# A change to a kernel

A Trainium2 kernel in raw Bass. Each change is traced through the code before it is run; then its result is given, and at the end why.

## The inputs

The reference program's inputs, by name, type and shape:

~~~text
x: float32 [12500, 256]
src: int32 [200000]
dst: int32 [200000]
L0_gnn_eps: float32 [1]
L0_gnn_W1: float32 [256, 512]
L0_gnn_b1: float32 [512]
L0_gnn_W2: float32 [512, 256]
L0_gnn_b2: float32 [256]
L0_gnn_gamma: float32 [256]
L0_gnn_beta: float32 [256]
L0_ffn_gate_w: float32 [256, 8]
L0_ffn_gate_b: float32 [8]
L0_ffn_w1: float32 [8, 256, 1024]
L0_ffn_b1: float32 [8, 1024]
L0_ffn_w2: float32 [8, 1024, 256]
L0_ffn_b2: float32 [8, 256]
~~~

## The kernel

This version passes the check below. Parts that the changes do not touch are left out, as marked.

~~~python
import math
from contextlib import ExitStack
from dataclasses import dataclass
import numpy as np
import concourse.bass as bass
from concourse import mybir
ALU = mybir.AluOpType
ACT = mybir.ActivationFunctionType
AX = mybir.AxisListType
RMAX = bass.bass_isa.ReduceOp.max
F32 = mybir.dt.float32
F16 = mybir.dt.float16
I32 = mybir.dt.int32
P = 128
N = 12500
D = 256
NE = 200000
NX = 8
F = 1024
CAP = -(-5 * N // (4 * NX))
DK = D // P
H1 = 2 * D
H1C = H1 // P
FC = F // P
QT = 4
QN = QT * P
# ... lines 27 to 38 left out
HT = FIRST[NU]
# ... lines 40 to 47 left out
HG = _group
SINGLE = 40 * RG
NG = -(-(ET - HT) // GT)
NIT = -(-NG // RG)
EP = HT + NG * GT
PT = 4
NP = EP // PT
# ... lines 55 to 60 left out
SLOTS = QN * -(-CAP // QN)
SG = SLOTS // QN
ROW = D + 12
R5 = 5
X_SCALE, W_SCALE, MID_SCALE = 2.0 ** 10, 2.0 ** 8, 2.0 ** 4
# ... lines 66 to 71 left out
TILES, MIXED = {}, {}
# ... lines 73 to 98 left out
def walk(engine, stages, count, ring):
    def step(s):
        for stage, lag in stages:
            if 0 <= s - lag < count:
                stage(s - lag, (s - lag) % ring, (s - lag) // ring)
    for s in range(ring):
        step(s)
    with engine.Fori(1, count // ring - 1) as it:
        for j in range(ring):
            for stage, lag in stages:
                stage(it * ring + j - lag, (j - lag) % ring, it if j >= lag else it - 1)
    for s in range(count - ring, count + max(lag for _, lag in stages)):
        step(s)
def wait_count(engine, sem, value, register, step=1):
    if isinstance(value, int):
        engine.wait_ge(sem, value)
    else:
        engine.wait_ge(sem, register)
        engine.reg_add(register, register, step)
def counter(engine, name, start):
    register = engine.alloc_register(name)
    engine.reg_mov(register, start)
    return register
def at(q, n=1):
    return bass.ds(q * n, n)
def kernel_program(nc, x, src, dst, src_tail, dst_tail, eps, W1, b1, W2, b2, gamma, beta, gate_w, gate_b,
                   w1, xb1, w2, xb2, out):
    table = nc.dram_tensor("table", (P, NB, 2 * D), F16, kind="Internal").ap()
# ... lines 127 to 129 left out
    with ExitStack() as whole:
# ... lines 131 to 139 left out
        with ExitStack() as gnn:
# ... lines 141 to 146 left out
            with ExitStack() as edges:
                def lend(name, shape, dt):
                    return edges.enter_context(nc.sbuf_tensor(name, shape, dt))
                words, cols = halves.lend(I32, NG), halves.lend(I32, HG)
# ... lines 151 to 161 left out
                b1s = lend("b1s", [P, H1C], F32)
                b2s = lend("b2s", [P, DK], F32)
                with ExitStack() as signals:
                    norm = stage_norm(nc, signals, x, src, dst, src_tail, dst_tail, eps, b1, b2, gamma, beta, table,
# ... lines 166 to 223 left out
def stage_norm(nc, signals, x, src, dst, src_tail, dst_tail, eps, b1, b2, gamma, beta, table, rows_of, targets,
               ident, epsc, nodes, plan, halves, w1f, w2f, W1s, W2s, b1s, b2s, gam, bet):
    with ExitStack() as ctx:
        def sb(name, shape, dt):
            return ctx.enter_context(nc.sbuf_tensor(name, shape, dt))
        def sem(name):
            return signals.enter_context(nc.semaphore(name))
# ... lines 231 to 243 left out
        ends = sb("n_ends", [P, 2 * NP + 2 * HT], F32)
# ... lines 245 to 256 left out
        high = block[:, 0, 0:HT]
# ... lines 258 to 267 left out
        s_pad, s_src, s_dst, s_w, s_eps = sem("n_pad"), sem("n_src"), sem("n_dst"), sem("n_w"), sem("n_eps_in")
# ... lines 269 to 275 left out
        def norm_sync(sp):
            def load(q, j, rnd):
# ... lines 278 to 288 left out
            sp.dma_start(epsb[:, :], eps.unsqueeze(0).broadcast_to((P, 1))).then_inc(s_eps, 16)
# ... lines 290 to 314 left out
        def norm_gpsimd(pool):
# ... lines 316 to 332 left out
            nc.gpsimd.affine_select(out=ident[:, :], in_=ident[:, :], compare_op=ALU.not_equal, fill=1.0,
                                    base=0, pattern=[[-1, P]], channel_multiplier=1).then_inc(s_id, 1)
            pool.wait_ge(s_ends, 1)
            nc.gpsimd.partition_all_reduce(most[:, :], ends[:, :], P, RMAX).then_inc(s_most, 1)
            pool.wait_ge(s_self, 1)
            pool.wait_ge(s_id, 2)
        def norm_scalar(act):
            with nc.allow_non_contiguous_dma(reason="small vectors"):
                for tile, vector in ((b1s, b1), (b2s, b2), (gam, gamma), (bet, beta)):
                    act.dma_start(tile[:, :], vector.rearrange("(c p) -> p c", p=P)).then_inc(s_w, 16)
            def std(q, j, rnd):
                act.wait_ge(s_var, q + 1)
                nc.scalar.activation(sd[:, j, :], mv[:, j, :, 1], ACT.Sqrt, scale=1.0 / X_SCALE**2,
                                     bias=epsl[:, 0:1]).then_inc(s_std, 1)
            def parts(q, j, rnd):
                act.wait_ge(s_rst, q * 2 + 2)
                for t in range(QT):
                    ins = nc.scalar.activation(nodes[:, at(q), t * D:(t + 1) * D].rearrange("p a d -> p (a d)"),
                                               xin[:, j, t, :], ACT.Identity,
                                               bias=off[:, j, t:t + 1], scale=rsl[:, j, t:t + 1])
# ... lines 353 to 356 left out
                nc.scalar.activation(pair[:, j, :, 0:D], quad_rows(q), ACT.Identity).then_inc(s_hi, 1)
# ... lines 358 to 360 left out
            act.wait_ge(s_w, 64)
        def norm_vector(dve):
# ... lines 363 to 367 left out
            def then(ins):
                link[0] += 1
                ins.then_inc(s_rng, 1)
                dve.wait_ge(s_rng, link[0])
# ... lines 372 to 386 left out
            def norm(q, j, rnd):
                dve.wait_ge(s_std, q + 1)
                nc.vector.reciprocal(rsl[:, j, :], sd[:, j, :]).then_inc(s_rst, 1)
# ... lines 390 to 392 left out
            def low(q, j, rnd):
# ... lines 394 to 398 left out
            def extremes():
# ... lines 400 to 409 left out
                dve.sem_inc(s_ends, 1)
            def sources():
# ... lines 412 to 419 left out
                dve.sem_inc(s_rows, 1)
# ... lines 421 to 493 left out
            def columns():
# ... lines 495 to 514 left out
            dve.sem_inc(s_plan, 1)
        return Norm(norm_sync, norm_gpsimd, norm_scalar, norm_vector, s_tab, s_kept, s_lo, s_self, s_plan, s_id)
def stage_edges(nc, norm, halves, table, rows_of, targets, buf, ident, nodes, plan, stats, w1f, w2f, W1, W2, W1s, W2s, b1s,
                b2s):
    with ExitStack() as ctx:
        def sb(name, shape, dt):
            return ctx.enter_context(nc.sbuf_tensor(name, shape, dt))
        def psum(name, shape, dt):
            return ctx.enter_context(nc.psum_tensor(name, shape, dt))
        def sem(name):
            return ctx.enter_context(nc.semaphore(name))
        OR = 6
        BANKS = 4
# ... lines 528 to 545 left out
        some = sb("e_some", [P, 2, PT], I32)
# ... lines 547 to 549 left out
        product = tally[:, BANKS - 1, :]
        up = psum("e_up", [P, 2, QN], F32)
        s_w = sem("e_w")
# ... lines 553 to 557 left out
        s_hrow, s_turn, s_hT, s_up, s_mid, s_down, s_h2 = (
# ... lines 559 to 579 left out
        def tiles_at(n, r):
            tiles = TILES.get(n, ())
# ... lines 582 to 594 left out
        with nc.Block() as block:
            @block.sync
            def _(sp):
# ... lines 598 to 603 left out
                sp.wait_ge(norm.s_plan, 1)
                with sp.If(general_rounds(sp) > 0):
                    with sp.Fori(0, general_rounds(sp)) as g:
                        sp.wait_ge(s_pfree, g + 1)
                        sp.dma_start(some[:, 0, :], rows_of[:, at(g, PT)]).then_inc(s_pin, 16)
                        sp.dma_start(some[:, 1, :], targets[:, at(g, PT)]).then_inc(s_pin, 16)
# ... lines 610 to 630 left out
            def _(pool):
                norm.gpsimd(pool)
                pool.wait_ge(norm.s_kept, 32)
# ... lines 634 to 643 left out
                pool.wait_ge(norm.s_plan, 1)
                with pool.If(general_rounds(pool) > 0):
                    with pool.Fori(0, general_rounds(pool)):
                        pool.wait_ge(s_pin, pinned)
                        pool.reg_add(pinned, pinned, 32)
                        for t in range(PT):
                            pool.indirect_dma_start(
                                some_rows[:, t, :], None, table.rearrange("p h d -> (p h) d"),
                                bass.IndirectOffsetOnAxis(ap=some[:, 0, t:t + 1], axis=0)).then_inc(s_pgot, 16)
# ... lines 653 to 675 left out
            def _(pe):
                turn = counter(pe, "turn", 1)
                pe.sem_inc(s_pfree, 1)
                pe.wait_ge(s_init, 1)
                pe.wait_ge(norm.s_plan, 1)
                pe.wait_ge(norm.s_id, 2)
                with pe.If(general_rounds(pe) > 0):
                    with pe.Fori(0, general_rounds(pe)) as g:
                        first, end_ = block_range(pe, pe.value_load(ranges_of[0:1, at(g)], min_val=0, max_val=1 << 14))
                        pe.wait_ge(s_pgot, g * (16 * PT) + 16 * PT)
                        with pe.Fori(first, end_):
                            pe.wait_ge(s_phot, turn)
                            pe.wait_ge(s_padd, turn)
# ... lines 689 to 695 left out
                        pe.wait_ge(s_psum, pe.snap(pe.snap(turn) - 1))
                        pe.sem_inc(s_pfree, 1)
                    pe.reg_mov(turn, 1)
                pe.sem_inc(s_tile, OR)
                pe.sem_inc(s_used, 2)
# ... lines 701 to 712 left out
                def gathered(n, r):
# ... lines 714 to 717 left out
                    with pe.Fori(0, left):
                        place = pe.snap(turn) % 2
                        pe.wait_ge(s_hot, turn)
                        pe.wait_ge(s_add, turn)
# ... lines 722 to 728 left out
                    pe.wait_ge(s_sum, turn)
                    pe.sem_inc(s_free, 1)
# ... lines 731 to 745 left out
                def quad(q, width=QN):
# ... lines 747 to 768 left out
                    ins.then_inc(s_down, 1)
                pe.reg_mov(turn, SINGLE + 1)
                pe.wait_ge(s_w, 32)
# ... lines 772 to 785 left out
            def _(act):
                norm.scalar(act)
                act.wait_ge(norm.s_lo, NQ)
                act.wait_ge(norm.s_self, 1)
                for q in range(OWN):
                    nc.scalar.activation(nodes[:, q, :], nodes[:, q, :], ACT.Identity,
                                         scale=plan.selfs[:, 0:1]).then_inc(s_own, 1)
                def blank(u):
# ... lines 794 to 798 left out
                    for i in range(COUNT_ZEROS):
                        a, b = i * ZR * ROW, min((i + 1) * ZR * ROW, HI * CW // 2)
                        nc.scalar.activation(all_counts[:, a:b], zero[:, 0:b - a], ACT.Identity).then_inc(s_blank, 1)
                def quad(q, width=QN):
                    k = ORDER.index(q)
                    act.wait_ge(s_turn, k + 1)
                    nc.scalar.activation(hT[:, :, 0:width], up[:, :, 0:width], ACT.Identity).then_inc(s_hT, 1)
                    for c in range(H1C):
                        act.wait_ge(s_up, k * H1C + (c + 1))
                        nc.scalar.activation(mid[:, c, 0:width], up[:, c % 2, 0:width], ACT.Relu,
                                             bias=b1s[:, c:c + 1]).then_inc(s_mid, 1)
                    act.wait_ge(s_down, k + 1)
                    for c in range(DK):
                        nc.scalar.activation(nodes[:, q, c * QN:c * QN + width], up[:, c, 0:width], ACT.Identity,
                                             bias=b2s[:, c:c + 1]).then_inc(s_h2, 1)
                act.wait_ge(norm.s_plan, 1)
                act.dma_start(W1s[:, :, :], W1.rearrange("(k p) f -> p k f", p=P)).then_inc(s_w, 16)
                act.dma_start(W2s[:, :, :], W2.rearrange("(k p) f -> p k f", p=P)).then_inc(s_w, 16)
# ... lines 817 to 825 left out
            def _(dve):
                norm.vector(dve)
                turn = counter(dve, "turn", 1)
# ... lines 829 to 834 left out
                dve.wait_ge(norm.s_kept, 32)
                dve.wait_ge(s_own, OWN)
                dve.wait_ge(s_own2, NQ - OWN)
                def one_hot(rows, number, place, tiles, s_made):
                    nc.vector.tensor_scalar(rel[:, place, 0:tiles], rows, plan.base[:, block_no(number)], None,
                                            ALU.subtract).then_inc(s_made, 1)
                    dve.wait_ge(s_made, turn)
# ... lines 842 to 845 left out
                def add_sums(place, number):
                    row = blocks_of[:, block_no(number), :].rearrange("p a d -> p (a d)")
                    return nc.vector.scalar_tensor_tensor(out=row, in0=sums[:, place, 0:D], scalar=1.0 / X_SCALE,
                                                          in1=row, op0=ALU.mult, op1=ALU.add)
                dve.sem_inc(s_padd, 1)
                with dve.If(general_rounds(dve) > 0):
                    with dve.Fori(0, general_rounds(dve)) as g:
                        first, end_ = block_range(dve, dve.value_load(ranges_of[0:1, at(g)], min_val=0, max_val=1 << 14))
                        dve.wait_ge(s_pin, g * 32 + 32)
                        nc.vector.tensor_copy(somef[:, :], some[:, 1, :]).then_inc(s_flush, 1)
                        dve.wait_ge(s_flush, g + 1)
                        with dve.Fori(first, end_) as number:
                            one_hot(somef[:, :], dve.snap(number), 0, PT, s_prel).then_inc(s_phot, 1)
                            dve.wait_ge(s_psum, turn)
                            dve.wait_ge(s_padd, turn)
                            add_sums(0, dve.snap(number)).then_inc(s_padd, 1)
                            dve.reg_add(turn, turn, 1)
                    dve.wait_ge(s_padd, turn)
# ... lines 864 to 866 left out
                dve.sem_inc(s_sum, 1)
                dve.sem_inc(s_add, 1)
# ... lines 869 to 871 left out
                def add_window(place, group):
                    for b, mask in ((0, plan.above), (1, plan.below)):
                        row = blocks_of[:, block_no(dve.snap(dve.snap(last) + b)), :].rearrange("p a d -> p (a d)")
# ... lines 875 to 893 left out
                def gathered(n, r):
# ... lines 895 to 898 left out
                    with dve.Fori(0, windows) as window:
# ... lines 900 to 903 left out
                        dve.wait_ge(s_rel, turn)
# ... lines 905 to 908 left out
                        dve.wait_ge(s_sum, turn)
                        dve.wait_ge(s_add, turn)
# ... lines 911 to 914 left out
                def then(ins):
                    flushed[0] += 1
                    ins.then_inc(s_spread, 1)
                    dve.wait_ge(s_spread, flushed[0])
                def one_hots(t):
# ... lines 920 to 922 left out
                    nc.vector.tensor_scalar(tall[:, t % OR, KEY:OH], plan.iota[:, 0:P], plan.low[:, t:t + 1], None,
                                            ALU.is_equal).then_inc(s_tall, 1)
# ... lines 925 to 948 left out
                def spread(u, turns):
# ... lines 950 to 952 left out
                    for half in range(2):
                        for b, mask in ((0, plan.upper), (1, plan.lower)):
                            row = blocks_of[:, block_no(dve.snap(first + b)), :].rearrange("p a d -> p (a d)")
# ... lines 956 to 984 left out
                dve.wait_ge(s_sum, turn)
                dve.wait_ge(s_add, turn)
# ... lines 987 to 1006 left out
def stage_route(nc, signals, x, gate_w, gate_b, buf, out, ident, epsc, nodes, stats, gam, bet, w1, xb1, w2, w1f, w2f,
                b1f, halves):
    with ExitStack() as ctx:
        def sb(name, shape, dt):
            return ctx.enter_context(nc.sbuf_tensor(name, shape, dt))
        def psum(name, shape, dt):
            return ctx.enter_context(nc.psum_tensor(name, shape, dt))
        def sem(name):
            return signals.enter_context(nc.semaphore(name))
# ... lines 1016 to 1018 left out
        scale = sb("r_scale", [P, DK], F32)
# ... lines 1020 to 1030 left out
        row = sb("r_row", [P, R5, QT, ROW], F32)
# ... lines 1032 to 1050 left out
        tiles = sb("r_tiles", [1, 2, NX], I32)
# ... lines 1052 to 1061 left out
        s_w, s_whi, s_split, s_tiles = sem("r_w"), sem("x_whi"), sem("x_split"), sem("x_tiles_s")
# ... lines 1063 to 1071 left out
        def route_sync(sp):
            sp.dma_start(gw[:, :, :], gate_w.rearrange("(k p) e -> p k e", p=P)).then_inc(s_gw, 16)
            sp.dma_start(gb[:, :], gate_b.unsqueeze(0).broadcast_to((P, NX))).then_inc(s_gw, 16)
            load_expert(sp, nc, w1, xb1, w2, w1f, w2f, b1f, 0, s_w)
            def load(q, j, rnd):
# ... lines 1077 to 1084 left out
            def store(q, j, rnd):
                sp.wait_ge(s_x2, q + 1)
                if isinstance(q, int) and q == NQ - 1:
                    sp.dma_start(out[q * QN:q * QN + P, :], row[:, j, 0, 0:D]).then_inc(s_out[j], 16)
                    sp.dma_start(out[q * QN + P:N, :], row[0:N - q * QN - P, j, 1, 0:D]).then_inc(s_out[j], 16)
                else:
                    sp.dma_start(out[at(q, QN), :].rearrange("(t p) d -> p t d", p=P),
                                 row[:, j, :, 0:D]).then_inc(s_out[j], 16)
# ... lines 1093 to 1097 left out
        def route_gpsimd(pool):
            nc.gpsimd.memset(row[:, :, :, D + 3:D + 4], 0.0).then_inc(s_rows, 1)
# ... lines 1100 to 1106 left out
            nc.gpsimd.affine_select(out=tri[:, :], in_=ones[:, :], compare_op=ALU.is_ge, fill=0.0,
                                    base=0, pattern=[[1, P]], channel_multiplier=-1).then_inc(s_tri, 1)
            bound = pool.to_reg(NX * SLOTS - 1)
            def scatter(q, j):
# ... lines 1111 to 1118 left out
        def route_tensor(pe):
            def turn(q, j, rnd):
# ... lines 1121 to 1147 left out
            def counts(q, j, rnd):
# ... lines 1149 to 1154 left out
                for t in range(QT - 1):
                    ins = nc.tensor.matmul(count[:, t + 1:QT, :], ones[:, :],
                                           hot[:, t, :].unsqueeze(1).broadcast_to((P, QT - 1 - t, NX)),
# ... lines 1158 to 1161 left out
            walk(pe, [(turn, 1), (counts, 4), (gate, 3), (turn_back, 2)], NQ, R5)
            pe.wait_ge(s_slot, NQ)
            nc.tensor.matmul(count[:, 0, :], ones[:, :], seen[:, NQ % R5, :], start=True, stop=True).then_inc(s_count, 1)
        def route_scalar(act):
            act.wait_ge(s_bn, 1)
            nc.scalar.activation(bns[:, :], bnv[:, :, 1], ACT.Sqrt, bias=epsc[:, 0:1]).then_inc(s_bnsd, 1)
            act.wait_ge(s_gw, 32)
            nc.scalar.activation(gwh[:, :, :], gw[:, :, :], ACT.Identity, scale=W_SCALE).then_inc(s_gwh, 1)
            act.wait_ge(s_bn, 2)
            def norm(q, j, rnd):
                if not (isinstance(q, int) and q == 0):
                    act.wait_ge(s_turn, q)
                for k in range(DK):
                    ins = nc.scalar.activation(
                        hbn[:, k, :], nodes[:, at(q), k * QN:(k + 1) * QN].rearrange("p a b -> p (a b)"),
                        ACT.Identity, bias=shift[:, k:k + 1], scale=scale[:, k:k + 1])
                ins.then_inc(s_hbn, 1)
            def rows(q, j, rnd):
# ... lines 1180 to 1182 left out
                for t in range(QT):
                    ins = nc.scalar.activation(xn[:, t, :], row[:, j, t, 0:D], ACT.Identity,
                                               bias=row[:, j, t, D + 1:D + 2], scale=row[:, j, t, D:D + 1])
                ins.then_inc(s_xn, 1)
            def std(q, j, rnd):
                act.wait_ge(s_var, q + 1)
                nc.scalar.activation(sd[:, j, :], mv[:, j, :, 1], ACT.Sqrt, bias=epsc[:, 0:1]).then_inc(s_std, 1)
            def columns(q, j, rnd):
# ... lines 1191 to 1193 left out
                nc.scalar.activation(xTh[:, :, :], back[:, :, :], ACT.Identity, scale=X_SCALE).then_inc(s_xT, 1)
            walk(act, [(columns, 3), (rows, 2), (norm, 0), (std, 1)], NQ, R5)
            act.wait_ge(s_w, 48)
            nc.scalar.activation(halves.w1h[:, 0, :, :], w1f[:, :, :], ACT.Identity, scale=W_SCALE)
            nc.scalar.activation(halves.w2h[:, 0, :, :], w2f[:, :, :], ACT.Identity, scale=W_SCALE).then_inc(s_whi, 1)
        def route_vector(dve):
# ... lines 1200 to 1203 left out
            nc.vector.reciprocal(bnr[:, :], bns[:, :]).then_inc(s_node, 1)
            dve.wait_ge(s_node, 1)
            nc.vector.tensor_tensor(scale[:, :], bnr[:, :], gam[:, :], ALU.mult).then_inc(s_node, 1)
            dve.wait_ge(s_node, 2)
            nc.vector.tensor_tensor(ms[:, :], bnv[:, :, 0], scale[:, :], ALU.mult).then_inc(s_node, 1)
# ... lines 1209 to 1211 left out
            nc.vector.scalar_tensor_tensor(out=gwl[:, :, :], in0=gw[:, :, :], scalar=W_SCALE, in1=gwh[:, :, :],
# ... lines 1213 to 1215 left out
            nc.vector.tensor_scalar(pad[:, :], node1[:, :], float(N), SKIP, ALU.is_gt,
# ... lines 1217 to 1222 left out
            stat_seen = counter(dve, "r_stat_seen", R5)
            def add(q, j, rnd):
# ... lines 1225 to 1232 left out
                nc.vector.tensor_tensor(row[:, j, :, 0:D], turned[:, :, :], xin[:, j, :, :],
                                        ALU.add).then_inc(s_x2, 1)
                dve.wait_ge(s_x2, q + 1)
                for t in range(QT):
                    ins = nc.vector.bn_stats(st[:, j, t, :], row[:, j, t, 0:D])
# ... lines 1238 to 1242 left out
            def low_columns(q, j, rnd):
# ... lines 1244 to 1247 left out
            def norm(q, j, rnd):
                dve.wait_ge(s_std, q + 1)
                nc.vector.reciprocal(row[:, j, :, D], sd[:, j, :]).then_inc(s_rstd, 1)
                dve.wait_ge(s_rstd, q * 2 + 1)
                nc.vector.scalar_tensor_tensor(out=row[:, j, :, D + 1], in0=mv[:, j, :, 0], scalar=-1.0,
                                               in1=row[:, j, :, D], op0=ALU.mult, op1=ALU.mult
# ... lines 1254 to 1265 left out
            def route(q, j, rnd):
# ... lines 1267 to 1269 left out
                picked(q, 1, nc.vector.scalar_tensor_tensor(
                    out=lg[:, :, :], in0=logit[:, :, :], scalar=1.0 / (X_SCALE * W_SCALE),
                    in1=gb[:, :].unsqueeze(1).broadcast_to((P, QT, NX)), op0=ALU.mult, op1=ALU.add))
# ... lines 1273 to 1282 left out
                picked(q, 3, nc.vector.tensor_tensor(row[:, j, :, D + 4:ROW], lg[:, :, :],
                                                     mx[:, :].unsqueeze(2).broadcast_to((P, QT, NX)), ALU.subtract))
# ... lines 1285 to 1289 left out
                picked(q, 4, nc.vector.scalar_tensor_tensor(
                    out=cand[:, :, :], in0=row[:, j, :, D + 4:ROW], scalar=0.0,
                    in1=rev[:, :].unsqueeze(1).broadcast_to((P, QT, NX)), op0=ALU.is_ge, op1=ALU.mult))
                if before:
                    placed(p, 4, nc.vector.tensor_scalar(over[:, :], pos[:, :], float(CAP), SKIP, ALU.is_gt, ALU.mult))
# ... lines 1295 to 1301 left out
                picked(q, 6, nc.vector.tensor_tensor(hot[:, :, :], rev[:, :].unsqueeze(1).broadcast_to((P, QT, NX)),
                                                     best[:, :].unsqueeze(2).broadcast_to((P, QT, NX)),
                                                     ALU.is_equal))
                if before:
                    placed(p, 6, nc.vector.tensor_scalar(row[:, i, :, D + 2], node1[:, at(p, QT)], 1.0, None, ALU.mult))
# ... lines 1307 to 1314 left out
            def last_slots(p, i):
# ... lines 1316 to 1323 left out
                placed(p, 4, nc.vector.tensor_scalar(over[:, :], pos[:, :], float(CAP), SKIP, ALU.is_gt, ALU.mult))
                placed(p, 4)
                placed(p, 5, nc.vector.tensor_tensor(slot2[:, :], slot[:, :], over[:, :], ALU.add))
                placed(p, 6, nc.vector.tensor_scalar(row[:, i, :, D + 2], node1[:, at(p, QT)], 1.0, None, ALU.mult))
# ... lines 1328 to 1330 left out
            walk(dve, [(low_columns, 3), (add, 1), (route, 3), (norm, 1)], NQ, R5)
            last_slots(NQ - 1, (NQ - 1) % R5)
            dve.wait_ge(s_count, NQ + 1)
            nc.vector.tensor_scalar(tiles[:, 0, :], count[0:1, 0, :], float(CAP), float(P - 1), ALU.min,
                                    ALU.add).then_inc(s_tiles, 1)
            dve.wait_ge(s_tiles, 1)
            nc.vector.tensor_scalar(tiles[:, 1, :], tiles[:, 0, :], 7, None, ALU.arith_shift_right).then_inc(s_tiles, 1)
            dve.wait_ge(s_tiles, 2)
            nc.vector.scalar_tensor_tensor(out=halves.words[:, :], in0=tiles[:, 1, 1:NX:2], scalar=32.0,
                                           in1=tiles[:, 1, 0:NX:2], op0=ALU.mult, op1=ALU.add).then_inc(s_tiles, 1)
            dve.wait_ge(s_whi, 1)
            nc.vector.tensor_scalar(halves.b1[:, 0, :], b1f[:, :], MID_SCALE, None, ALU.mult)
            nc.vector.scalar_tensor_tensor(out=halves.w1l[:, 0, :, :], in0=w1f[:, :, :], scalar=W_SCALE,
                                           in1=halves.w1h[:, 0, :, :], op0=ALU.mult, op1=ALU.subtract)
            nc.vector.scalar_tensor_tensor(out=halves.w2l[:, 0, :, :], in0=w2f[:, :, :], scalar=W_SCALE,
# ... lines 1346 to 1348 left out
def stage_experts(nc, route, buf, w1, xb1, w2, xb2, out, ident, w1f, w2f, b1f, halves):
    with ExitStack() as ctx:
        def sb(name, shape, dt):
            return ctx.enter_context(nc.sbuf_tensor(name, shape, dt))
        def psum(name, shape, dt):
            return ctx.enter_context(nc.psum_tensor(name, shape, dt))
        def sem(name):
            return ctx.enter_context(nc.semaphore(name))
        NS = NX * SG
        R8 = 2 * SG
# ... lines 1359 to 1364 stand in the diff
        xn = sb("x_xn", [P, QT, D], F32)
        xTh = sb("x_xTh", [P, 2, DK, QN], F16)
        xTl = sb("x_xTl", [P, 2, DK, QN], F16)
        midf = sb("x_midf", [P, MB, QN], F32)
        midh = sb("x_midh", [P, 2, FC, QN], F16)
        midl = sb("x_midl", [P, 2, FC, QN], F16)
        ex = sb("x_ex", [P, QT, NX], F32)
        tot = sb("x_tot", [P, QT], F32)
# ... lines 1373 to 1386 stand in the diff
        s_row = [sem(f"x_row{j}") for j in range(RW)]
        s_scat = [sem(f"x_scat{j}") for j in range(RW)]
        s_w, s_whi, s_split, s_tiles = sem("x_w"), route.s_whi, route.s_split, route.s_tiles
        s_xn, s_turn, s_xT, s_xlo, s_up, s_mid, s_mlo, s_down, s_exp, s_meta, s_yv, s_res = (
            sem("x_xn_s"), sem("x_turn"), sem("x_xT_s"), sem("x_xlo"), sem("x_up_s"), sem("x_mid_s"), sem("x_mlo"),
            sem("x_down_s"), sem("x_exp"), sem("x_meta"), sem("x_yv"), sem("x_res_s"))
        def expert(j, rnd):
            return rnd * 2 + j // SG
        def tile_counts(engine):
            word = engine.alloc_register("round_word")
            engine.wait_ge(s_tiles, 3)
# ... lines 1398 to 1417 stand in the diff
            def _(sp):
                route.sync(sp)
                def weights(s, j, rnd):
                    e = expert(j, rnd)
                    if j % SG or (isinstance(s, int) and e + 1 >= NX):
                        return
                    if isinstance(s, int) and e == 0:
                        sp.wait_ge(s_split, 1)
                    else:
                        sp.wait_ge(s_res, e * SG)
                    fetch(e + 1, (j // SG + 1) % 2)
                def fetch(e, h):
                    load_expert(sp, nc, w1, xb1, w2, w1f, w2f, b1f, e, s_w)
                    bias(e, h)
                def bias(e, h):
                    sp.dma_start(b2s[:, h, :], xb2[at(e), :].broadcast_to((P, D))).then_inc(s_w, 16)
                def load(s, j, rnd):
                    if not (isinstance(s, int) and s < RW):
                        sp.wait_ge(s_res, s - RW + 1)
# ... lines 1437 to 1472 stand in the diff
                            ).then_inc(s_scat[j], 16)
                    wait_count(pool, s_res, s + 1, ready)
                    branch(sent, j, work, skip)
# ... lines 1476 to 1482 stand in the diff
            def _(pe):
                route.tensor(pe)
                take, branch = tile_counts(pe)
                ups = pe.alloc_register("ups_word")
                downs = pe.alloc_register("downs_word")
                def turn(s, j, rnd):
                    pe.wait_ge(s_xn, s + 1)
                    if not (isinstance(s, int) and s == 0):
# ... lines 1491 to 1496 left out
                def product_up(s, j, rnd):
                    h = j // SG
                    def work(tiles):
                        pe.wait_ge(s_split, expert(j, rnd) + 1)
                        pe.wait_ge(s_xlo, s + 1)
                        for c in range(FC):
                            cols = slice(c * P, (c + 1) * P)
                            if not (isinstance(s, int) and s == 0 and c < MB):
                                pe.wait_ge(s_mid, s * FC + c + 1 - MB)
                            passes = [(w, x, k) for k in range(DK) for w, x in ((w1h, xTh), (w1h, xTl), (w1l, xTh))]
                            for n, (w, x, k) in enumerate(passes):
                                ins = nc.tensor.matmul(up[:, c % MB, 0:tiles * P], w[:, h, k, cols],
                                                       x[:, j % 2, k, 0:tiles * P],
                                                       start=(n == 0), stop=(n == len(passes) - 1))
                            ins.then_inc(s_up, 1)
                    def skip():
# ... lines 1513 to 1525 stand in the diff
                                      for m, w in ((midh, w2h), (midh, w2l), (midl, w2h))]
                            for n, (m, w, k) in enumerate(passes):
                                ins = nc.tensor.matmul(down[:, t, :], m[:, j % 2, k, rows], w[:, h, k, :],
                                                       start=(n == 0), stop=(n == len(passes) - 1))
                        ins.then_inc(s_down, 1)
                    def skip():
# ... lines 1532 to 1539 stand in the diff
                take, branch = tile_counts(act)
                mids = act.alloc_register("mids_word")
                def columns(s, j, rnd):
                    act.wait_ge(s_turn, s + 1)
                    if not (isinstance(s, int) and s < 2):
                        act.wait_ge(s_up, s * FC - FC)
                    nc.scalar.activation(xTh[:, j % 2, :, :], turned[:, :, :], ACT.Identity,
                                         scale=X_SCALE).then_inc(s_xT, 1)
# ... lines 1548 to 1558 stand in the diff
                        for c in range(FC):
# ... lines 1560 to 1574 stand in the diff
                        return
                    if not (isinstance(s, int) and e == 1):
                        act.wait_ge(s_down, (e - 1) * SG)
                    high_weights(e, (j // SG + 1) % 2)
                def high_weights(e, h):
                    act.wait_ge(s_w, e * 64 + 16)
# ... lines 1581 to 1592 stand in the diff
                        dve.wait_ge(s_turn, s)
                    for t in range(QT):
                        ins = nc.vector.tensor_scalar(xn[:, t, :], row[:, j, t, 0:D], row[:, j, t, D:D + 1],
                                                      row[:, j, t, D + 1:D + 2], ALU.mult, ALU.add)
                    ins.then_inc(s_xn, 1)
                def split(s, j, rnd):
                    e = expert(j, rnd) + 1
                    if j % SG or (isinstance(s, int) and e >= NX):
                        return
                    low_weights(e, (j // SG + 1) % 2)
                def low_weights(e, h):
                    dve.wait_ge(s_whi, e + 1)
                    nc.vector.tensor_scalar(b1s[:, h, :], b1f[:, :], MID_SCALE, None, ALU.mult)
                    nc.vector.scalar_tensor_tensor(out=w1l[:, h, :, :], in0=w1f[:, :, :], scalar=W_SCALE,
                                                   in1=w1h[:, h, :, :], op0=ALU.mult, op1=ALU.subtract)
                    nc.vector.scalar_tensor_tensor(out=w2l[:, h, :, :], in0=w2f[:, :, :], scalar=W_SCALE,
                                                   in1=w2h[:, h, :, :], op0=ALU.mult, op1=ALU.subtract
                                                   ).then_inc(s_split, 1)
                def low_columns(s, j, rnd):
                    dve.wait_ge(s_xT, s + 1)
                    nc.vector.scalar_tensor_tensor(out=xTl[:, j % 2, :, :], in0=turned[:, :, :], scalar=X_SCALE,
                                                   in1=xTh[:, j % 2, :, :], op0=ALU.mult, op1=ALU.subtract
                                                   ).then_inc(s_xlo, 1)
                def meta(s, j, rnd):
                    dve.wait_ge(s_exp, s + 1)
                    if not (isinstance(s, int) and s < RW):
                        dve.wait_ge(s_scat[j], rnd * (16 * QT))
# ... lines 1620 to 1663 stand in the diff
    from concourse.bass_utils import run_bass_kernel_spmd
    def edge_tiles(a):
        a = np.asarray(a)
        return np.ascontiguousarray(a[:EFULL * P].reshape(EFULL, P).T), np.ascontiguousarray(a[EFULL * P:, None])
    src_full, src_tail = edge_tiles(src)
    dst_full, dst_tail = edge_tiles(dst)
    arrays = {
        "x": x, "src": src_full, "dst": dst_full, "src_tail": src_tail, "dst_tail": dst_tail, "eps": L0_gnn_eps,
        "W1": L0_gnn_W1, "b1": L0_gnn_b1, "W2": L0_gnn_W2, "b2": L0_gnn_b2, "gamma": L0_gnn_gamma,
# ... lines 1673 to 1676 left out
    ins, aps = {}, {}
# ... lines 1678 to 1684 left out
~~~

## The check

Each version is built for the chip and then run in the instruction-level simulator with its race detector on. The run must end, and the outputs must be finite and agree with the reference within bounds. A version can fail by a data race, a semaphore race, a deadlock, NaN or inf, wrong values, a read of memory that it has not written, or a refusal by the build. The simulator fills memory that was never written with NaN and refuses most reads of bytes that still belong to an earlier tile.

## Change 1, to the kernel above

~~~diff
--- before.py
+++ after.py
@@ -1359,6 +1359,7 @@
         RR = 4
         RW = R8
         MB = 4
+        GUARD, META = 6, 5
         w1h, w1l, w2h, w2l, b1s, words = halves.w1h, halves.w1l, halves.w2h, halves.w2l, halves.b1, halves.words
         b2s = sb("x_b2s", [P, 2, D], F32)
         row = sb("x_row", [P, RW, QT, ROW], F32)
@@ -1373,14 +1374,15 @@
         prob = sb("x_prob", [P, RW, QT], F32)
         gone = sb("x_gone", [P, QT], F32)
         nodei = sb("x_nodei", [P, RW, QT], I32)
-        yb = sb("x_yb", [P, QT, D], F32)
+        share = sb("x_share", [P, RW, QT], F32)
+        b2p = sb("x_b2p", [P, 2, QT, D], F32)
         y = sb("x_y", [P, QT, D], F32)
         up1 = sb("x_up1", [P, QT, D], F32)
         dn1 = sb("x_dn1", [P, QT, D], F32)
         fine = sb("x_fine", [P, QT, D], I32)
         res = sb("x_res", [P, RR, QT, D], F32)
         still = sb("x_still", [16, D], F32)
-        s_still = sem("x_still_s")
+        s_still, s_b2p = sem("x_still_s"), sem("x_b2p_s")
         turned = psum("x_turned", [P, DK, QN], F32)
         up = psum("x_up", [P, MB, QN], F32)
         down = psum("x_down", [P, QT, D], F32)
@@ -1398,20 +1400,20 @@
             def take(s, j, rnd):
                 if j == 0:
                     engine.reg_mov(word, engine.value_load(words[0:1, at(rnd)], min_val=0, max_val=1023))
-            def branch(own, j, work, skip, narrow=False):
+            def branch(own, j, work, skip, steps=1):
                 if j == 0:
                     engine.reg_mov(own, word)
                 used = engine.snap(engine.snap(own) % 32) if j < SG else engine.snap(engine.snap(own) // 32)
-                with engine.If(used > j % SG * QT):
-                    if narrow:
-                        with engine.If(used > j % SG * QT + QT // 2):
-                            work(QT)
-                        with engine.Else():
-                            work(QT // 2)
-                    else:
-                        work()
-                with engine.Else():
-                    skip()
+                base = j % SG * QT
+                def between(low, high):
+                    if high - low == 1:
+                        return work(high * QT // steps) if high else skip()
+                    middle = (low + high + 1) // 2
+                    with engine.If(used > base + (middle - 1) * QT // steps):
+                        between(middle, high)
+                    with engine.Else():
+                        between(low, middle)
+                between(-1, steps)
             return take, branch
         with nc.Block() as block:
             @block.sync
@@ -1437,36 +1439,38 @@
                     sp.dma_start(row[:, j, :, :],
                                  buf[at(s, QN), :].rearrange("(t p) d -> p t d", p=P)).then_inc(s_row[j], 16)
                 bias(0, 0)
-                walk(sp, [(load, 0), (weights, 3)], NS, R8)
+                walk(sp, [(load, 0), (weights, 4)], NS, R8)
             @block.gpsimd
             def _(pool):
                 route.gpsimd(pool)
-                ready = counter(pool, "x_ready", R8 + 1 - 3)
+                ready = counter(pool, "x_ready", R8 + 1 - 4)
                 take, branch = tile_counts(pool)
                 lows = pool.alloc_register("lows_word")
                 sent = pool.alloc_register("sent_word")
                 bound = pool.to_reg(N - 1)
                 def low_hidden(s, j, rnd):
-                    def work():
+                    def work(tiles):
+                        cols = slice(0, tiles * P)
                         if not (isinstance(s, int) and s < 2):
                             pool.wait_ge(s_down, s - 1)
                         for c in range(FC):
                             pool.wait_ge(s_mid, s * FC + c + 1)
-                            nc.gpsimd.tensor_tensor(midl[:, j % 2, c, :], midf[:, c % MB, :], midh[:, j % 2, c, :],
+                            nc.gpsimd.tensor_tensor(midl[:, j % 2, c, cols], midf[:, c % MB, cols], midh[:, j % 2, c, cols],
                                                     ALU.subtract).then_inc(s_mlo, 1)
                     def skip():
                         if not (isinstance(s, int) and s == 0):
                             pool.wait_ge(s_mlo, s * FC)
                         pool.sem_inc(s_mlo, FC)
-                    branch(lows, j, work, skip)
+                    branch(lows, j, work, skip, 2)
                 def scatter(s, j, rnd):
-                    def work():
-                        for t in range(QT):
+                    def work(tiles):
+                        for t in range(tiles):
                             pool.indirect_dma_start(
                                 out, bass.IndirectOffsetOnAxis(ap=nodei[:, j, t:t + 1], axis=0),
                                 res[:, j % RR, t, :], None, bounds_check=bound, oob_is_err=False).then_inc(s_scat[j], 16)
-                    def skip():
-                        for t in range(QT):
+                        skip(tiles)
+                    def skip(tiles=0):
+                        for t in range(tiles, QT):
                             pool.indirect_dma_start(
                                 out, bass.IndirectOffsetOnAxis(ap=nodei[0:16, j, t:t + 1], axis=0),
                                 still[:, :], None, bounds_check=bound, oob_is_err=False
@@ -1476,7 +1480,7 @@
                 pool.wait_ge(s_row[0], 16)
                 nc.gpsimd.memset(still[:, :], 0.0).then_inc(s_still, 1)
                 pool.wait_ge(s_still, 1)
-                walk(pool, [(take, 0), (low_hidden, 1), (scatter, 3)], NS, R8)
+                walk(pool, [(take, 0), (low_hidden, 2), (scatter, 4)], NS, R8)
                 for j in range(RW):
                     pool.wait_ge(s_scat[j], 16 * QT * (NS // RW))
             @block.tensor
@@ -1513,13 +1517,13 @@
                         if not (isinstance(s, int) and s == 0):
                             pe.wait_ge(s_up, s * FC)
                         pe.sem_inc(s_up, FC)
-                    branch(ups, j, work, skip, narrow=True)
+                    branch(ups, j, work, skip, QT)
                 def product_down(s, j, rnd):
                     h = j // SG
                     def work(tiles):
                         pe.wait_ge(s_mlo, s * FC + FC)
                         if not (isinstance(s, int) and s == 0):
-                            pe.wait_ge(s_yv, s * 7 - 6)
+                            pe.wait_ge(s_yv, (s - 1) * GUARD + 1)
                         for t in range(tiles):
                             rows = slice(t * P, (t + 1) * P)
                             passes = [(m, w, k) for k in range(FC)
@@ -1532,8 +1536,8 @@
                         if not (isinstance(s, int) and s == 0):
                             pe.wait_ge(s_down, s)
                         pe.sem_inc(s_down, 1)
-                    branch(downs, j, work, skip, narrow=True)
-                walk(pe, [(take, 0), (turn, 0), (product_up, 1), (product_down, 2)], NS, R8)
+                    branch(downs, j, work, skip, QT)
+                walk(pe, [(take, 0), (turn, 1), (product_up, 2), (product_down, 3)], NS, R8)
             @block.scalar
             def _(act):
                 route.scalar(act)
@@ -1548,11 +1552,12 @@
                 def expo(s, j, rnd):
                     act.wait_ge(s_row[j], rnd * 16 + 16)
                     if not (isinstance(s, int) and s == 0):
-                        act.wait_ge(s_meta, s * 3)
+                        act.wait_ge(s_meta, s * META)
                     nc.scalar.activation(ex[:, :, :], row[:, j, :, D + 4:ROW], ACT.Exp).then_inc(s_exp, 1)
                 def hidden(s, j, rnd):
                     h = j // SG
-                    def work():
+                    def work(tiles):
+                        cols = slice(0, tiles * P)
                         if not (isinstance(s, int) and s < 2):
                             act.wait_ge(s_down, s - 1)
                         act.wait_ge(s_split, expert(j, rnd) + 1)
@@ -1560,15 +1565,25 @@
                             act.wait_ge(s_up, s * FC + c + 1)
                             if not (isinstance(s, int) and s == 0 and c < MB):
                                 act.wait_ge(s_mlo, s * FC + c + 1 - MB)
-                            for m in (midf[:, c % MB, :], midh[:, j % 2, c, :]):
-                                ins = nc.scalar.activation(m, up[:, c % MB, :], ACT.Relu, bias=b1s[:, h, c:c + 1],
+                            for m in (midf[:, c % MB, cols], midh[:, j % 2, c, cols]):
+                                ins = nc.scalar.activation(m, up[:, c % MB, cols], ACT.Relu, bias=b1s[:, h, c:c + 1],
                                                            scale=MID_SCALE / (X_SCALE * W_SCALE))
                             ins.then_inc(s_mid, 1)
+                        act.wait_ge(s_w, expert(j, rnd) * 64 + 16)
+                        act.wait_ge(s_meta, s * META + META)
+                        if not (isinstance(s, int) and s < 2):
+                            act.wait_ge(s_yv, (s - 2) * GUARD + 1)
+                        for t in range(QT):
+                            ins = nc.scalar.activation(b2p[:, j % 2, t, :], b2s[:, h, :], ACT.Identity,
+                                                       scale=prob[:, j, t:t + 1])
+                        ins.then_inc(s_b2p, 1)
                     def skip():
                         if not (isinstance(s, int) and s == 0):
                             act.wait_ge(s_mid, s * FC)
+                            act.wait_ge(s_b2p, s)
                         act.sem_inc(s_mid, FC)
-                    branch(mids, j, work, skip)
+                        act.sem_inc(s_b2p, 1)
+                    branch(mids, j, work, skip, 2)
                 def split(s, j, rnd):
                     e = expert(j, rnd) + 1
                     if j % SG or (isinstance(s, int) and e >= NX):
@@ -1581,12 +1596,13 @@
                     nc.scalar.activation(w1h[:, h, :, :], w1f[:, :, :], ACT.Identity, scale=W_SCALE)
                     nc.scalar.activation(w2h[:, h, :, :], w2f[:, :, :], ACT.Identity, scale=W_SCALE
                                          ).then_inc(s_whi, 1)
-                walk(act, [(take, 0), (expo, 0), (columns, 0), (hidden, 1), (split, 3)], NS, R8)
+                walk(act, [(take, 0), (expo, 0), (columns, 1), (hidden, 2), (split, 4)], NS, R8)
             @block.vector
             def _(dve):
                 route.vector(dve)
                 take, branch = tile_counts(dve)
                 ends = dve.alloc_register("ends_word")
+                firsts = dve.alloc_register("firsts_word")
                 def norm(s, j, rnd):
                     dve.wait_ge(s_row[j], rnd * 16 + 16)
                     if not (isinstance(s, int) and s == 0):
@@ -1620,44 +1636,58 @@
                     nc.vector.tensor_reduce(tot[:, :], ex[:, :, :], AX.X, ALU.add).then_inc(s_meta, 1)
                     nc.vector.tensor_scalar(gone[:, :], row[:, j, :, D + 2], 0.5, SKIP, ALU.is_lt,
                                             ALU.mult).then_inc(s_meta, 1)
-                    dve.wait_ge(s_meta, s * 3 + 2)
-                    nc.vector.reciprocal(prob[:, j, :], tot[:, :])
+                    dve.wait_ge(s_meta, s * META + 2)
+                    nc.vector.reciprocal(prob[:, j, :], tot[:, :]).then_inc(s_meta, 1)
                     nc.vector.scalar_tensor_tensor(out=nodei[:, j, :], in0=row[:, j, :, D + 2], scalar=-1.0,
                                                    in1=gone[:, :], op0=ALU.add, op1=ALU.add).then_inc(s_meta, 1)
-                guard_seen = counter(dve, "x_guard_seen", (R8 - 3) * 7 + 6)
+                    dve.wait_ge(s_meta, s * META + 3)
+                    nc.vector.tensor_scalar(share[:, j, :], prob[:, j, :], 1.0 / (MID_SCALE * W_SCALE), None,
+                                            ALU.mult).then_inc(s_meta, 1)
+                made_seen = counter(dve, "x_made_seen", (R8 - 4) * GUARD + 1)
+                guard_seen = counter(dve, "x_guard_seen", (R8 - 4) * GUARD + 5)
+                def product(s, j, rnd):
+                    def work(tiles):
+                        dve.wait_ge(s_down, s + 1)
+                        dve.wait_ge(s_b2p, s + 1)
+                        if not (isinstance(s, int) and s == 0):
+                            dve.wait_ge(s_res, s)
+                        for t in range(tiles):
+                            ins = nc.vector.scalar_tensor_tensor(out=y[:, t, :], in0=down[:, t, :], scalar=share[:, j, t:t + 1],
+                                                                 in1=b2p[:, j % 2, t, :], op0=ALU.mult, op1=ALU.add)
+                        ins.then_inc(s_yv, 1)
+                    def skip():
+                        if not (isinstance(s, int) and s == 0):
+                            dve.wait_ge(s_yv, s * GUARD)
+                        dve.sem_inc(s_yv, 1)
+                    branch(firsts, j, work, skip)
                 def finish(s, j, rnd):
                     r = j % RR
                     def then(k, ins):
                         ins.then_inc(s_yv, 1)
-                        dve.wait_ge(s_yv, s * 7 + k)
-                    def work():
-                        dve.wait_ge(s_down, s + 1)
-                        dve.wait_ge(s_w, expert(j, rnd) * 64 + 16)
-                        then(1, nc.vector.scalar_tensor_tensor(
-                            out=yb[:, :, :], in0=down[:, :, :], scalar=1.0 / (MID_SCALE * W_SCALE),
-                            in1=b2s[:, j // SG, :].unsqueeze(1).broadcast_to((P, QT, D)), op0=ALU.mult, op1=ALU.add))
-                        then(2, nc.vector.tensor_tensor(y[:, :, :], yb[:, :, :],
-                                                        prob[:, j, :].unsqueeze(2).broadcast_to((P, QT, D)), ALU.mult))
-                        nc.vector.tensor_scalar(up1[:, :, :], y[:, :, :], 0.0, 1e4, ALU.is_gt, ALU.mult).then_inc(s_yv, 1)
-                        nc.vector.tensor_scalar(dn1[:, :, :], y[:, :, :], 0.0, -1e4, ALU.is_lt, ALU.mult).then_inc(s_yv, 1)
-                        then(5, nc.vector.tensor_scalar(fine[:, :, :], y[:, :, :], 0.0, 0.0, ALU.mult, ALU.is_equal))
-                        nc.vector.tensor_tensor(up1[:, :, :], up1[:, :, :], dn1[:, :, :], ALU.add).then_inc(s_yv, 1)
-                        wait_count(dve, s_yv, s * 7 + 6, guard_seen, 7)
-                        then(7, nc.vector.copy_predicated(up1[:, :, :], fine[:, :, :], y[:, :, :]))
+                        dve.wait_ge(s_yv, s * GUARD + k)
+                    def work(tiles):
+                        some = slice(0, tiles)
+                        wait_count(dve, s_yv, s * GUARD + 1, made_seen, GUARD)
+                        nc.vector.tensor_scalar(up1[:, some, :], y[:, some, :], 0.0, 1e4, ALU.is_gt, ALU.mult).then_inc(s_yv, 1)
+                        nc.vector.tensor_scalar(dn1[:, some, :], y[:, some, :], 0.0, -1e4, ALU.is_lt, ALU.mult).then_inc(s_yv, 1)
+                        then(4, nc.vector.tensor_scalar(fine[:, some, :], y[:, some, :], 0.0, 0.0, ALU.mult, ALU.is_equal))
+                        nc.vector.tensor_tensor(up1[:, some, :], up1[:, some, :], dn1[:, some, :], ALU.add).then_inc(s_yv, 1)
+                        wait_count(dve, s_yv, s * GUARD + 5, guard_seen, GUARD)
+                        then(6, nc.vector.copy_predicated(up1[:, some, :], fine[:, some, :], y[:, some, :]))
                         if not (isinstance(s, int) and s < RR):
                             dve.wait_ge(s_scat[(j - RR) % RW], (rnd + j // RR) * (16 * QT))
-                        nc.vector.tensor_tensor(res[:, r, :, :], up1[:, :, :], row[:, j, :, 0:D],
+                        nc.vector.tensor_tensor(res[:, r, some, :], up1[:, some, :], row[:, j, some, 0:D],
                                                 ALU.add).then_inc(s_res, 1)
                     def skip():
                         if not isinstance(s, int):
-                            dve.reg_add(guard_seen, guard_seen, 7)
+                            dve.reg_add(made_seen, made_seen, GUARD)
+                            dve.reg_add(guard_seen, guard_seen, GUARD)
                         if not (isinstance(s, int) and s == 0):
-                            dve.wait_ge(s_yv, s * 7)
                             dve.wait_ge(s_res, s)
-                        dve.sem_inc(s_yv, 7)
+                        dve.sem_inc(s_yv, GUARD - 1)
                         dve.sem_inc(s_res, 1)
-                    branch(ends, j, work, skip)
-                walk(dve, [(take, 0), (norm, 0), (meta, 0), (split, 4), (finish, 3), (low_columns, 0)], NS, R8)
+                    branch(ends, j, work, skip, 2)
+                walk(dve, [(take, 0), (product, 4), (low_columns, 1), (norm, 0), (meta, 0), (split, 5), (finish, 4)], NS, R8)
 def kernel(x, src, dst, L0_gnn_eps, L0_gnn_W1, L0_gnn_b1, L0_gnn_W2, L0_gnn_b2, L0_gnn_gamma, L0_gnn_beta,
            L0_ffn_gate_w, L0_ffn_gate_b, L0_ffn_w1, L0_ffn_b1, L0_ffn_w2, L0_ffn_b2):
     import concourse.bacc as bacc
~~~

### Trace

**1. The hunks, in order.**
- Constants `GUARD, META = 6, 5`.
- Buffers: `yb` (4096 B per partition) goes; `share` (128 B) and `b2p` (8192 B) come; semaphore `s_b2p` comes.
- `branch` becomes a recursive `between(-1, steps)`.
- SP: `weights` lag 3 to 4.
- Pool: `ready` start 5, lags 2 and 4, `low_hidden` by columns, `scatter` by tiles.
- PE: lags 1, 2, 3; the `s_yv` wait is `(s - 1) * GUARD + 1`; steps `QT`.
- ACT: `s_meta` by 5; `hidden` narrows and writes `b2p`; lags 1, 2, 4.
- DVE: `meta` makes `share`; new `product`; `finish` counts 6; `split` lag 5.

**2. Geometry.** CAP = 1954, SLOTS = 2048, SG = 4, NS = 32, R8 = RW = 8, FC = 8. `walk` runs steps 0..7, then the loop with it = 1, 2, then 24 up to the drain. A lag of 5 is below the ring of 8, so `take` cannot overwrite `word` before a lagged j = 0 copies it into `own`.

**3. `s_yv` count.** `product` adds 1; `finish` adds up1 (2), dn1 (3), fine (4), add (5), copy_predicated (6). The skips add 1 and `GUARD - 1` = 5. First looped finish: it = 1, j = 0, s = 4, so 4*6+1 = 25 and 29. The registers start at (8-4)*6+1 = 25 and 29. Both skip and work advance both by 6. Pool's first looped scatter is slot 4, needing `s_res` 5, and `ready` starts at 5. The numbers agree.

**4. `s_meta` count.** tot 1, gone 2, reciprocal 3, nodei 4, share 5. The wait at `s * META + 3` comes after nodei is issued: can nodei's increment stand in for the reciprocal's? The Trainium skill's tensor page calls the VectorE queue strict FIFO, and the reciprocal is issued first on it, so the third increment is the reciprocal's. `expo(s)` waits s*5, the whole of slot s-1, before overwriting `ex`.

**5. `b2p`, the new cross-engine buffer.** ACT reads `prob` after `s_meta >= s*5+5` and `b2s` after `s_w >= e*64+16`. It writes half j%2 after `s_yv >= (s-2)*6+1`, which is product(s-2), the last reader of that half. `product` waits `s_b2p >= s+1`. For expert 0 the value 16 is bias(0,0); fetch(1) waits only `s_split >= 1`, so its increments could in principle reach 16 first. The removed DVE wait used the same number, and fetch(1) was then at SP step 3; the new arrangement adds no earlier fetch. The printed lines do not order the two, so this is a residual doubt. Overwriting `b2s[h]` waits `s_res >= e*SG`, behind the products of expert e-1, which waited for `b2p`.

**6. y and down.** `product(s)` waits `s_res >= s`, so finish(s-1) has read `y`. PE down(s) waits product(s-1) through `(s-1)*6+1`. `finish` waits s*6+1 before reading `y`. `share[:, j, t:t+1]` is a [P,1] fp32 scalar, one input is in PSUM and the other in SBUF, which is legal. `share` is finished before `product` through the chain `s_meta` to ACT to `s_b2p`.

**7. Deadlock by steps.** At step k DVE begins with product(k-4), needing down(k-4) from PE step k-1. That needs low_hidden(k-4) at Pool step k-2 and product(k-5) at DVE step k-1. PE turn(k-1) needs norm(k-1) from DVE step k-1. ACT columns(k-1) needs that turn and up(k-3). hidden(k-2) needs meta(k-2) and product(k-4). low_columns(k-1) follows columns(k-1). Pool scatter(k-4) needs finish(k-4) in the same step, and Pool's next low_hidden comes after it. Every edge goes to an earlier step or an earlier place in the same step.

**8. Weights.** ACT split for e runs at step 4e, DVE's at 4e+1, hidden(4e) at 4e+2. SP fetch(e) at step 4e needs finish(4e-5), DVE step 4e-1. DVE split(e) precedes finish(4e-1) at step 4e+3, which gates fetch(e+1), so `w1f` is not overwritten early. No cycle appears.

**9. `branch` thresholds.** A call covers levels low+1..high. The true arm is `between(middle, high)`, level middle+1 and up, yet the test is `used > base + (middle - 1) * QT // steps`. Let u = used - base.
- steps 1: middle 0, test u > -4, else skip.
- steps 2: u > 0 gives 4; u in {-1, 0} gives 2; lower skips.
- steps 4: tiles = u+1, clipped to 0..4.

So each stage does one unit more than needed, never less. Needed tiles are always computed.

**10. Is the surplus harmless?** With used = 13 the slots have u = 13, 9, 5, 1. At u = 1 PE does 2 tiles and all else 4. Stale PSUM columns come from slot 2, which was full. Surplus rows carry node column below 0.5, `gone` adds SKIP, and `bounds_check=bound, oob_is_err=False` drops them. This assumes empty `buf` rows hold initialised data; the lines that prepare `buf` are left out.

At u = 0 (used 12) PE does 1, ACT and finish 2, product and scatter 4. Scatter reads `res[:, 3, 2:4]`; if this is expert 0, those bytes were never written by a finish, though their rows are dropped. At u = -1 PE skips while ACT works on stale `up`; PE's next writes still wait on `s_mid`, which ACT raises, so order holds.

**11. u in {-2, -3}.** `product` works but `finish` skips. The skip does `sem_inc(s_yv, 5)` after waiting only for `s_res >= s`, so in the drain, where `meta` no longer runs, the product's own increment may be pending. Before the drain, `meta`'s `s_meta` waits stand between `product` and `finish` and cover the product's increment, and in the drain no PE work follows such a slot, so PE's `s*6+1` is not met by the skip. The mismatch needs an expert with 9 or 10 tiles (or 5, 6, 1, 2), that is at most 1280 rows, against a mean of 12500/8 = 1562, about 13 tiles. The counts depend on the inputs, which are not shown.

**12. Space.** Net growth is 4224 B per partition. The total cannot be formed from the printed lines.

**13. Weighing.** Counts, waits and lags close. The off-by-one in `between` is over-computation, harmless at 13 or more tiles. It turns dangerous when an expert is light: an unwritten `res` read for expert 0 at 12 or fewer. With roughly balanced routing the likelier course is a pass. The riskiest new access is `product` reading `b2p`, closed by `dve.wait_ge(s_b2p, s + 1)`. The forecast is a pass, with substantial doubt left by the thresholds.

Verdict before the run: it passes the check (chance of passing: 56 in 100).

### Result

The version read memory that it had not written, or went out of bounds.

~~~text
RuntimeError: Attempt to read data for sbuf tensor x_res (id: 110) accessed memory that's potentially conflicting with
  - r_row (line 1011, 
~~~

## Trying a fix

Step 10 found it: the unwritten `x_res` bytes still belong to `r_row`; the message is cut there. Step 9's threshold opens it. Correcting that alone leaves `scatter` reading four tiles at u = 1 or 2 where `finish` writes two, so `scatter` needs step count 2 too.

~~~diff
--- before.py
+++ after.py
@@ -1410,5 +1410,5 @@
                         return work(high * QT // steps) if high else skip()
                     middle = (low + high + 1) // 2
-                    with engine.If(used > base + (middle - 1) * QT // steps):
+                    with engine.If(used > base + middle * QT // steps):
                         between(middle, high)
                     with engine.Else():
@@ -1477,5 +1477,5 @@
                             ).then_inc(s_scat[j], 16)
                     wait_count(pool, s_res, s + 1, ready)
-                    branch(sent, j, work, skip)
+                    branch(sent, j, work, skip, 2)
                 pool.wait_ge(s_row[0], 16)
                 nc.gpsimd.memset(still[:, :], 0.0).then_inc(s_still, 1)
~~~

Every stage now works exactly when u > 0, which also closes the skip mismatch of step 11. `scatter` and `finish` both take two tiles at u = 1 or 2 and four above, and each scatter slot still issues four DMAs. `product` reads stale but, after a full first slot, written columns of `down`. Remaining risks are the unordered `s_w` value 16 of step 5, the nodei increment issued before the wait for 3, and an expert 0 with fewer than four tiles. A pass is likely. Chance of passing: 85 in 100.

The patched version passed the check.

The run confirms the two hunks together, not either alone; it was not on a chip. They cure the fault and give up no part of the change. "Every stage now works exactly when u > 0" holds only for stages that call `branch`: `norm`, `meta`, `expo`, `turn` and `columns` run at any u. `product` still takes four tiles at u = 1 or 2, where `finish` uses two; count 2 would narrow it.

## Why change 1 failed

In most reads, that of a DMA source such as `scatter`'s among them, a reader may take no tile that nothing has written yet; stale data that an earlier slot left in the same buffer is not refused. The rule comes from the check, which refuses most reads of bytes that still belong to an earlier tile, and this one even when the destination row is dropped. Before the change `scatter` and `finish` shared the test `used > j % SG * QT`, and `finish` wrote all of `res[:, r, :, :]`. In the failing version `scatter`, with step count 1, takes four tiles at every u above -4, while `finish` fills two at u = 0 or -1 and none at u = -2 or -3. In the slots of expert 0 no earlier slot has filled that part of `res`.

On a chip the surplus rows of this read should be dropped by `bounds_check=bound, oob_is_err=False`, so for it likely only the checker objects; the preparation of `buf` is not printed.

The trace in hindsight. Step 10 reached the cause: "those bytes were never written by a finish, though their rows are dropped". Step 13 set it aside: "With roughly balanced routing the likelier course is a pass". That was assumed. Twelve tiles hold 12 * 128 = 1536 rows, and the mean is 12500 / 8 = 1562.5, so expert 0 falls to 12 tiles at only about 27 rows under the mean, less than two per cent of it.

Step 13 also took `product` reading `b2p` for the riskiest new access and called it closed by its wait. In the failing version, at u = -2 or -3, `hidden` skips yet still raises `s_b2p`, so `product` reads a half that this slot did not write. The corrected threshold makes both skip there.

Step 4 drew completion of the reciprocal from VectorE's FIFO queue. The patched version keeps those lines and passed, so the step's conclusion is not what failed here.

The skip mismatch of step 11 needs u = -2 or -3. In the patched version `product` and `finish` both skip there, in queue order; whether the failing run reached such a slot is not shown.

To carry over. When producer and consumer of a buffer get branches with different step counts, tabulate for every tile count what each covers; a source tile that no one wrote is a refused read even if its rows are dropped at the destination. Compare the bad counts with the mean load before calling them rare.
